# A change to a kernel

A Trainium2 kernel in raw Bass. Each change is traced through the code before it is run; then its result is given, and at the end why.

## The inputs

From the reference program:

~~~python
kernel_name = 'mk_decoder_postln_d1_seqx_r4_3a9f37'
~~~

The reference program's inputs, by name, type and shape:

~~~text
x: float32 [4, 512, 512]
ctx_2048: float32 [4, 512, 512]
L0_attn_Wq: float32 [512, 512]
L0_attn_Wkv_down: float32 [512, 128]
L0_attn_Wk_up: float32 [128, 512]
L0_attn_Wv_up: float32 [128, 512]
L0_xattn_W_qkv: float32 [1536, 512]
L0_xattn_W_o: float32 [512, 512]
L0_xattn_beta_q: float32 []
L0_xattn_beta_k: float32 []
L0_xattn_gate: float32 []
L0_xattn_log_tau: float32 []
L0_ffn_Wg: float32 [8, 512, 512]
L0_ffn_Wu: float32 [8, 512, 512]
L0_ffn_Wd: float32 [8, 512, 512]
L0_ffn_Ga: float32 [2, 512, 64]
L0_ffn_Gb: float32 [2, 64, 512]
L0_ffn_Ua: float32 [2, 512, 64]
L0_ffn_Ub: float32 [2, 64, 512]
L0_ffn_Da: float32 [2, 512, 64]
L0_ffn_Db: float32 [2, 64, 512]
L0_ffn_Wr: float32 [512, 8]
L0_ffn_temperature: float32 [1]
~~~

## The kernel

This version passes the check below. Parts that the changes do not touch are left out, as marked.

~~~python
import math
from contextlib import ExitStack
import numpy as np
import concourse.bass as bass
from concourse import mybir
from concourse.alu_op_type import AluOpType as ALU
ACT = mybir.ActivationFunctionType
AX = mybir.AxisListType.X
F32 = mybir.dt.float32
F16 = mybir.dt.float16
BF16 = mybir.dt.bfloat16
P = 128
B, S, D = 4, 512, 512
H, HD, NOPE = 16, 32, 8
ROPE = HD - NOPE
# ... lines 16 to 19 left out
TT = S // P
DT = D // P
FT = F // P
N = B * S
# ... lines 24 to 27 left out
SW = 64.0
# ... lines 29 to 33 left out
G = 4
TRI = sum((i + 1) * P for i in range(TT))
OFF = {4: 0, 3: 512, 1: 896, 2: 1024}
A_NEXT = ("xT", "c", "row", "rope", "rhi", "rlo", "v", "cat0", "bqn", "maxn", "mTn")
A_KIND = {"mTn": "mT"}
A_PER = {"xT": DT, "c": 1, "row": 2 * TT, "v": TT, "cat0": 2 * TT, "cat1": 2 * TT, "mT": H // G, "pv": H}
A_BANK = {"xT": (6, 7, 6, 7),
          "cat1": (6, 7, 6, 7, 7, 7, 6, 6),
          "row": (6, 7, 7, 7, 6, 7, 6, 7),
# ... lines 43 to 46 left out
          "cat0": (6, 7, 6, 6, 7, 7, 7, 6),
          "mTn": (6,)}
def steps(text):
    return [(k, int(i)) for k, i in (word.split(".") for word in text.split())]
A_PE = steps("""
    xT.0 xT.1 bk.0 bq.5 cat1.0 cat1.1 xT.2 xT.3 bk.1 cat1.2 bq.6 cat1.3 row.0 cat1.4 bk.2 cat1.5 c.0 pv.0 bq.7
    cat1.6 row.1 bk.3 cat1.7 row.2 mT.1 bq.8 pv.1 v.0 row.3 bk.4 bq.9 pv.2 row.4 bq.10 v.1 pv.3 bq.11 bk.5 v.2
    row.5 bq.12 row.6 bk.6 mT.2 pv.4 bq.13 row.7 bk.7 cat0.0 bq.14 cat0.1 pv.5 bk.8 cat0.2 pv.6 cat0.3 bk.9
    cat0.4 bq.15 pv.7 cat0.5 bk.10 pv.8 cat0.6 cat0.7 bk.11 mT.3 pv.9 bqn.0 bk.12 pv.10 bqn.1 bk.13 pv.11 bk.14
    pv.12 bqn.2 bk.15 pv.13 bqn.3 v.3 pv.14 mTn.0 bqn.4 pv.15
""")
A_ACT = steps("""
    xT.0 xT.1 exp.0 xT.2 xT.3 exp.1 hi.0 hi.1 row.0 exp.2 c.0 pv.0 hi.2 row.1 rhi.0 exp.3 row.2 rhi.1 pv.1 hi.3
    row.3 v.0 exp.4 rhi.2 hi.4 pv.2 row.4 rhi.3 v.1 ln.0 pv.3 v.2 row.5 exp.5 rhi.4 hi.5 row.6 rhi.5 exp.6 pv.4
    hi.6 row.7 exp.7 rhi.6 pv.5 hi.7 exp.8 pv.6 hi.8 rhi.7 exp.9 pv.7 hi.9 exp.10 pv.8 hi.10 exp.11 hi.11 pv.9
    exp.12 pv.10 hi.12 exp.13 pv.11 hi.13 exp.14 pv.12 hi.14 exp.15 pv.13 hi.15 v.3 pv.14 pv.15
""")
A_DVE = steps("""
    xT.0 xT.1 cat1.0 cat1.1 max.5 xT.2 xT.3 cat1.2 res.0 cat1.3 lo.0 cat1.4 max.6 cat1.5 res.1 c.0 lo.1 cat1.6
    max.7 cat1.7 res.2 mT.1 rlo.0 lo.2 max.8 lo.3 rlo.1 v.0 max.9 rlo.2 res.3 max.10 v.1 lo.4 rlo.3 max.11 v.2
    ln.0 max.12 rlo.4 mT.2 lo.5 max.13 lo.6 cat0.0 rlo.5 cat0.1 max.14 cat0.2 lo.7 comb.0 cat0.3 cat0.4 max.15
    lo.8 rlo.6 cat0.5 rlo.7 lo.9 cat0.6 cat0.7 lo.10 mT.3 maxn.0 lo.11 comb.1 lo.12 maxn.1 comb.2 lo.13 maxn.2
    lo.14 maxn.3 v.3 lo.15 mTn.0 maxn.4 comb.3
""")
A_POOL = steps("""
    lo.0 rope.0 lo.1 rope.1 lo.2 rope.2 rope.3 lo.3 rope.4 lo.4 rope.5 lo.5 rope.6 lo.6 rope.7 lo.7 lo.8 lo.9
# ... lines 73 to 89 stand in the diff
def own_part(seq, kinds):
    return [u for u in seq if u[0] not in kinds]
A_FIN = [("res", t) for t in range(TT)] + [("ln", 0)]
def _four(kind, *ts):
# ... lines 94 to 172 left out
    def __init__(self, eng, sem, base=0):
        self.eng, self.sem, self.base, self.n = eng, sem, base, 0
    def link(self, ins, wait=None):
# ... lines 176 to 181 left out
    def passed(self, wait=None):
        (wait or self.eng.wait_ge)(self.sem, self.base + self.n)
def decoder(nc, a):
    ctx = ExitStack()
    def sem(name):
        return ctx.enter_context(nc.semaphore(name))
    def sb(stack, name, shape, dt=F32):
        return stack.enter_context(nc.sbuf_tensor(name, shape, dt))
    with ctx:
        banks = ctx.enter_context(nc.psum_tensor("banks", [P, 8, 512], F32))
        max_ps = banks[:, 0:3, :].rearrange("p b n -> p (b n)")
        st_ps = banks[:, 3:6, :].rearrange("p b n -> p (b n)")
        resid = sb(ctx, "resid", [P, NT, D])
        identf = sb(ctx, "identf", [P, P])
        ident16 = sb(ctx, "ident16", [P, P], F16)
# ... lines 197 to 206 left out
        wr16 = sb(ctx, "wr16", [P, DT, 2 * E], F16)
        temp = sb(ctx, "temp", [P, 2])
        sa = ctx.enter_context(ExitStack())
        x_in = sb(sa, "x_in", [P, TT, D])
        xT = sb(sa, "xT", [P, 2, DT, S], F16)
        cT = sb(sa, "cT", [P, 2, S], F16)
        wq = sb(sa, "wq", [P, 2, DT, D], F16)
        wkvd = sb(sa, "wkvd", [P, 2, DT, LAT], F16)
        wku = sb(sa, "wku", [P, 2, D], F16)
        wvu = sb(sa, "wvu", [P, 2, D], F16)
        rows = sb(sa, "rows", [P, 4, H, HD])
        turn_a = sb(sa, "turn_a", [P, H, ROPE // 2, 2])
        turn_b = sb(sa, "turn_b", [P, H, ROPE // 2, 2])
        cossin = sb(sa, "cossin", [P, 2, TT, ROPE // 2, 2])
        cat = sb(sa, "cat", [P, 2 * TT, H, 3, HD], F16)
        vnext = sb(sa, "vnext", [P, H, TT, 66], F16)
        nm16 = sb(sa, "nm16", [P, TT, P], F16)
        own_small = sb(sa, "own_small", [P, H], F16)
        qcT = sb(sa, "qcT", [P, H, S], F16)
# ... lines 226 to 233 stand in the diff
        mask_kq = sb(sa, "mask_kq", [P, P], BF16)
        rsum = sb(sa, "rsum", [P, G, TT])
        x_res = sb(sa, "x_res", [P, TT, D])
        att = sb(sa, "att", [P, TT, D])
        raw_wq = pf[:, :, :].rearrange("p a n -> p (a n)")[:, 0:DT * D].rearrange("p (t n) -> p t n", t=DT)
        raw_osb = osb[:, :, :, :, :].rearrange("p a h t n -> p (a h t n)")
        raw_kvd = raw_osb[:, 0:DT * LAT].rearrange("p (t n) -> p t n", t=DT)
        raw_ku = raw_osb[:, 512:1024]
# ... lines 242 to 247 stand in the diff
        la_raw = qflat[:, 0:3072].bitcast(F32).rearrange("p (n t r) -> p n t r", n=6, t=4)
        laT = qflat[0:R, 3072:5120].rearrange("p (a h n) -> p a h n", a=2, h=2)
        lb_raw = kflat[:, 0:6144].bitcast(F32).rearrange("p (n d) -> p n d", n=6)
        lb16 = kflat[:, 6144:8192].rearrange("p (a h n) -> p a h n", a=2, h=2)
        sa.close()
# ... lines 253 to 255 left out
        cxT = sb(region, "cxT", [P, 2, DT, 512], F16)
        wqw = sb(region, "wqw", [P, 2, 4, D], F16)
        woT = sb(region, "woT", [P, 2, DT, D], F16)
        kq = sb(region, "kq", [P, 2, DT, 512], F16)
        x1row = sb(region, "x1row", [P, TT, D])
        x1T = sb(region, "x1T", [P, 2, 2, DT, P], F16)
        cw = sb(region, "cw", [P, 2, 4, D], F16)
# ... lines 263 to 269 left out
        attT = sb(region, "attT", [P, 2, 2, 4, P], F16)
        raw_q, raw_o = x1row, tsc
        region.close()
        w16 = [sb(ctx, f"w16_{m}", [P, 2, 2, 7, 2, P], F16) for m in range(2)]
        wd16 = sb(ctx, "wd16", [P, 2, 7, 2, 256], F16)
# ... lines 275 to 279 left out
        mid16 = sb(ctx, "mid16", [P, 3, 2, 7, 512], F16)
        msum = sb(ctx, "msum", [P, 4, 512])
        xc = sb(ctx, "xc", [P, PAIRS, 2, 8, 2, 512], F16)
# ... lines 283 to 293 left out
        own_rows = sem("own_rows")
        w_hi = sem("w_hi")
        w_lo = sem("w_lo")
# ... lines 297 to 299 left out
        a_hi = {k: sem(f"a_{k}_hi") for k in ("xT", "c", "v")}
# ... lines 301 to 310 left out
        exp_done = sem("exp_done")
        p_hi = sem("p_hi")
        p_lo_pool = sem("p_lo_pool")
        p_lo_dve = sem("p_lo_dve")
# ... lines 315 to 338 left out
        b_step = sem("b_step")
        b_var = sem("b_var")
        b_ln = sem("b_ln")
        b_rstd = sem("b_rstd")
        x2_written = sem("x2_written")
        x1_fetched = sem("x1_fetched")
        x2_kept = sem("x2_kept")
        la_loaded = [sem(f"la{n}_loaded") for n in range(6)]
        lb_loaded = [sem(f"lb{n}_loaded") for n in range(6)]
        wf_loaded = [sem(f"wf{n}_loaded") for n in range(6)]
        la_turned = sem("la_turned")
# ... lines 350 to 355 stand in the diff
        w_scaled = sem("w16_scaled")
        out_step = sem("out_step")
        xs_hi = sem("xs_hi")
        xs_lo = sem("xs_lo")
        xs_step = sem("xs_step")
        slice_loaded = [sem(f"slice{n}_loaded") for n in range(2)]
# ... lines 362 to 382 left out
        def a_bank(u):
            return banks[:, A_BANK[u[0]][u[1]], :]
# ... lines 385 to 388 left out
        def b_bank(u):
            return banks[:, B_BANK[u[0]][u[1]], :]
# ... lines 391 to 418 left out
        def x_blocks(b, half, cols):
            first = 2 * (b % 2)
            return xc[:, b // 2, half, first:first + 2, :, cols].rearrange("p b k n -> p (b k) n")
# ... lines 422 to 438 left out
        def slice_parts(q):
            e, m, f = SLICES[q]
            if m < 2:
                raw = stage[:, q % 2].rearrange("p (b k h n) -> p h b k n", b=2, k=2, h=2)
                sums = wsum[:, :, :].rearrange("p b (k n) -> p b k n", k=2)
                return [(w16[m][:, f, 1, 0:2], w16[m][:, f, 0, 0:2], raw[:, 0]),
                        (w16[m][:, f, 1, 2], w16[m][:, f, 0, 2], raw[:, 1, 1]),
                        (w16[m][:, f, 1, 3:7], w16[m][:, f, 0, 3:7], sums)]
            raw = stage[:, q % 2].rearrange("p (h n) -> p h n", h=2)
            return [(wd16[:, 1, 0:2, f], wd16[:, 0, 0:2, f], raw[:, :, 0:256]),
                    (wd16[:, 1, 2, f], wd16[:, 0, 2, f], raw[:, 1, 256:512]),
                    (wd16[:, 1, 3:7, f], wd16[:, 0, 3:7, f], wsum[:, :, :])]
        K3 = 3 * HD
# ... lines 452 to 455 left out
        def _(sp):
# ... lines 457 to 459 left out
            sp.dma_start(raw_wq, a["Wq"].rearrange("(t p) n -> p t n", p=P)).then_inc(w_loaded[0], 16)
            sp.dma_start(raw_kvd, a["Wkv"].rearrange("(t p) n -> p t n", p=P)).then_inc(w_loaded[1], 16)
            sp.dma_start(raw_ku, a["Wku"]).then_inc(w_loaded[2], 16)
            sp.dma_start(raw_vu, a["Wvu"]).then_inc(w_loaded[3], 16)
            sp.dma_start(cossin[:, :, :, :, :], a["cossin"]).then_inc(cossin_loaded, 16)
            for n in range(6):
                la, lb = (a[name][n // 3] for name in LORA[n % 3])
                sp.dma_start(la_raw[:, n], la.rearrange("(t p) r -> p t r", p=P)).then_inc(la_loaded[n], 16)
                sp.dma_start(lb_raw[:, n], lb).then_inc(lb_loaded[n], 16)
                if n % 2:
                    for k in (n - 1, n):
                        sp.dma_start(w_raw[k], a[WN[k % 3]][k // 3].rearrange("(t p) n -> p t n", p=P)).then_inc(wf_loaded[k], 16)
            sp.dma_start(wr_raw[:, :, :], a["Wr"].rearrange("(t p) e -> p t e", p=P)).then_inc(s_loaded, 16)
            for n, name in enumerate(("gate", "beta_q", "beta_k", "log_tau")):
                sp.dma_start(coef[:, n:n + 1], a[name].partition_broadcast(P)).then_inc(s_loaded, 16)
            sp.dma_start(temp[:, 0:1], a["temperature"].partition_broadcast(P)).then_inc(s_loaded, 16)
            def move_values(b, half):
                heads = slice(half * 8, half * 8 + 8)
                sp.wait_ge(a_ready["pv"], a_upto(b - 1, ("pv", half * 8 + 7)))
                sp.dma_start(vcat[:, heads], vnext[:, heads]).then_inc(v_moved[half], 16)
# ... lines 480 to 486 stand in the diff
            sp.wait_ge(cat_stored, 16)
# ... lines 488 to 494 stand in the diff
            load_x(x_res, 0, res_loaded)
            with sp.Fori(1, B - 1) as b:
                sp.wait_ge(a_ready["xT"], a_upto(b, ("xT", DT - 1)))
# ... lines 498 to 511 left out
            for half in range(2):
                sp.wait_ge(v_moved[half], B * 16 + FREE)
# ... lines 514 to 518 left out
            sp.wait_ge(st_ready, B * H + FREE)
# ... lines 520 to 554 left out
        def _(pool):
# ... lines 556 to 575 left out
                               pattern=[[1, P]], channel_multiplier=-1).then_inc(consts, 1)
            own_row = own_small[K3:K3 + G, :].rearrange("p (g j) -> p g j", j=G)
            pool.wait_ge(consts, 14)
            pool.memset(own_small[K3:K3 + G, :], 0.0).then_inc(own_rows, 1)
# ... lines 580 to 585 stand in the diff
                    if k == "rope":
                        n, t = nxt * (2 * TT) + i, i // 2
                        pool.wait_ge(a_drained["row"], a_upto(nxt, ("row", i)))
                        pool.wait_ge(roped, n * 4 + FREE)
                        pair = rows[:, i % 4, :, NOPE:HD].rearrange("p h (i two) -> p h i two", two=2)
                        for j, dst in ((0, turn_a), (1, turn_b)):
                            cs = cossin[:, j, t].unsqueeze(1).to_broadcast([P, H, ROPE // 2, 2])
                            nc.gpsimd.tensor_tensor(dst[:, :, :, :], pair, cs, ALU.mult).then_inc(roped, 1)
                        pool.wait_ge(roped, n * 4 + (2 + FREE))
                        half = NOPE + ROPE // 2
                        nc.gpsimd.tensor_tensor(rows[:, i % 4, :, NOPE:half], turn_a[:, :, :, 0], turn_a[:, :, :, 1],
                                                ALU.subtract).then_inc(roped, 1)
                        nc.gpsimd.tensor_tensor(rows[:, i % 4, :, half:HD], turn_b[:, :, :, 1], turn_b[:, :, :, 0],
                                                ALU.add).then_inc(roped, 1)
                    elif k == "lo":
                        pool.wait_ge(p_hi, b * H + (i + 1))
                        nc.gpsimd.tensor_tensor(plo[:, i % 2, 0:POOL_COLS], pf[:, i % 2, 0:POOL_COLS],
                                                phi[:, i % 2, 0:POOL_COLS], ALU.subtract).then_inc(p_lo_pool, 1)
# ... lines 604 to 614 left out
            def differences(p, k):
# ... lines 616 to 619 left out
                for j, blk in enumerate((0, 2, 3, 1)):
                    nc.gpsimd.tensor_tensor(xsum[:, j], xc[:, p, 0, blk, k], xc[:, p, 1, blk, k], ALU.add).then_inc(xs_step, 1)
# ... lines 622 to 634 left out
            def slice_blocks(q):
                m = SLICES[q][1]
                if m < 2:
                    raw = stage[:, q % 2].rearrange("p (t h n) -> p t h n", t=4, h=2)
                    a11, a12, a21, a22 = raw[:, 0:2, 0], raw[:, 2:4, 0], raw[:, 0:2, 1], raw[:, 2:4, 1]
                    sums = [wsum[:, j].rearrange("p (k n) -> p k n", k=2) for j in range(4)]
                else:
                    raw = stage[:, q % 2].rearrange("p (h n) -> p h n", h=2)
                    a11, a12, a21, a22 = raw[:, 0, 0:256], raw[:, 0, 256:512], raw[:, 1, 0:256], raw[:, 1, 256:512]
                    sums = [wsum[:, j] for j in range(4)]
                return a11, a12, a21, a22, sums
            def slice_sums(q):
# ... lines 647 to 653 left out
                if SLICES[q][1] < 2:
                    nc.gpsimd.tensor_tensor(s1, a21, a22, ALU.add).then_inc(ws_step, 1)
# ... lines 656 to 667 left out
            def early_lows(q):
                for k, (lo, hi, raw) in enumerate(slice_parts(q)):
                    pool.wait_ge(w_hi2, 3 * q + k + 1)
                    nc.gpsimd.tensor_tensor(lo, raw, hi, ALU.subtract).then_inc(w_early, 1)
# ... lines 672 to 695 left out
        def _(pe):
# ... lines 697 to 705 left out
            def heads(seq, b, nxt, earlier, first=0, end=None):
                for n, (k, i) in enumerate(seq[:end]):
# ... lines 708 to 723 left out
                    elif k == "c":
                        pe.wait_ge(w_lo, 2)
                        pe.wait_ge(a_drained["xT"], a_upto(own, ("xT", DT - 1)))
                        three(bank, lambda x, j: wkvd[:, x, j, :], lambda y, j: xT[:, y, j, :], DT, done)
                    elif k == "row":
                        ts = slice(i // 2 * P, (i // 2 + 1) * P)
                        if i == 0:
                            pe.wait_ge(w_lo, 1)
# ... lines 732 to 734 left out
                        else:
                            if i == 1:
                                pe.wait_ge(w_lo, 4)
# ... lines 738 to 743 left out
                    elif k in ("cat0", "cat1"):
                        pe.wait_ge(cat_lo, own * (2 * TT) + (i + 1 + FREE))
                        out = bank.bitcast(F16)
                        for j in range(8):
                            src = cat[:, i, (k == "cat1") * 8 + j].rearrange("p a n -> p (a n)")
                            mm = nc.tensor.transpose(out[0:K3, j * P:(j + 1) * P], src, ident16[:, :])
                        mm.then_inc(done, 1)
                    elif k in ("bq", "bqn"):
                        pe.wait_ge(max_done, (own * H + i) * 4 + FREE)
                        if k == "bqn" and i == 0:
                            pe.wait_ge(a_drained["cat0"], a_upto(own, ("cat0", 2 * TT - 1)))
                        if k == "bq" and i == 8:
                            pe.wait_ge(a_drained["cat1"], a_upto(own, ("cat1", 2 * TT - 1)))
                        for t in range(TT):
                            w = (t + 1) * P
                            o = OFF[t + 1]
                            nc.tensor.matmul(max_ps[:, o:o + w], qcT[0:K3, i, t * P:(t + 1) * P], kcT[0:K3, i, 0:w],
# ... lines 761 to 764 left out
                    elif k in ("mT", "mTn"):
                        pe.wait_ge(nm_ready, own * (H // G) + (i + 1 + FREE))
                        out = bank.bitcast(F16)
# ... lines 768 to 770 left out
                    elif k == "bk":
                        if i == 0:
                            pe.wait_ge(own_rows, 3)
                        if i % G == 0:
                            pe.wait_ge(a_drained["mT"], a_upto(own, ("mT", i // G)))
                        pe.wait_ge(exp_done, own * H + (i + FREE))
                        for t in range(TT):
                            w = S - t * P
                            o = OFF[TT - t]
                            nc.tensor.matmul(st_ps[:, o:o + w], kcT[0:K3 + G, i, t * P:(t + 1) * P],
                                             qcT[0:K3 + G, i, t * P:S], start=True, stop=False)
                            mm = nc.tensor.matmul(st_ps[:, o:o + P], identb[:, :], mask_kq[:, :], start=False, stop=True)
                        mm.then_inc(st_ready, 1)
                    elif k == "pv":
                        pe.wait_ge(p_lo_pool, own * H + (i + 1 + FREE))
                        pe.wait_ge(p_lo_dve, own * H + (i + 1 + FREE))
                        if i % 8 == 0:
                            pe.wait_ge(v_moved[i // 8], own * 16 + (16 + FREE))
                        for q in range(TT):
                            out = bank[:, q * 65:(q + 1) * 65]
                            for t in range(q + 1):
                                o = OFF[TT - t] + (q - t) * P
                                for x, w in enumerate((phi, plo)):
                                    mm = nc.tensor.matmul(out, w[:, i % 2, o:o + P], vcat[:, i, t, 0:65],
                                                          start=(t == 0 and x == 0), stop=(t == q and x == 1))
                        mm.then_inc(done, 1)
            def turn_factor(n):
                pe.wait_ge(la_loaded[n], 16)
                if n >= 2:
                    pe.wait_ge(lora_lo, 2 * (n - 1))
                for t in range(4):
                    mm = nc.tensor.transpose(banks[0:R, 4 + n % 2, t * P:(t + 1) * P], la_raw[:, n, t, :], identf[:, :])
                mm.then_inc(la_turned, 1)
            def low_rank(n):
                pe.wait_ge(lora_lo, 2 * (n + 1))
# ... lines 806 to 812 stand in the diff
                    turn_factor(u[1])
                elif u[0] == "fold":
                    low_rank(u[1])
                else:
# ... lines 817 to 823 stand in the diff
            pe.wait_ge(a_drained["mT"], a_upto(0, ("mT", 0)))
            with pe.Fori(0, B - 1) as b:
                heads(A_PE, b, b + 1, A_PE)
            heads(own_part(A_PE, A_NEXT), B - 1, B, A_PE)
            pe.wait_ge(max_done, B * H * 4 + FREE)
            pe.wait_ge(exp_done, B * H + FREE)
# ... lines 830 to 906 left out
            def product(out, l, r, k, start, stop):
# ... lines 908 to 945 left out
        def _(act):
            def scaled(out, in_, scale):
                return nc.scalar.activation(out, in_, ACT.Copy, scale=scale)
            act.wait_ge(consts, 14)
            def heads(seq, b, nxt):
                for k, i in seq:
# ... lines 952 to 954 left out
                    if k in ("xT", "c", "row", "v", "pv"):
                        act.wait_ge(a_ready[k], a_upto(own, u))
                    if k == "xT":
                        if i == 0:
                            act.wait_ge(a_ready["row"], a_upto(own - 1, ("row", 2 * TT - 2)))
                        scaled(xT[:, 0, i, :], a_bank(u), SX).then_inc(a_hi[k], 1)
                    elif k == "c":
                        act.wait_ge(a_ready["v"], a_upto(own - 1, ("v", TT - 1)))
                        scaled(cT[:, 0, :], a_bank(u), 1.0 / SW).then_inc(a_hi[k], 1)
                    elif k == "row":
                        act.wait_ge(cat_lo, own * (2 * TT) + (i - 3 + FREE))
                        scaled(rows[:, i % 4], a_bank(u).rearrange("p (h n) -> p h n", h=H), SQ / (SX * SW))\
                            .then_inc(a_drained[k], 1)
                    elif k == "v":
# ... lines 969 to 971 left out
                        scaled(vnext[:, :, i, 0:HD], a_bank(u).rearrange("p (h n) -> p h n", h=H), SV / (SX * SW))\
                            .then_inc(a_hi[k], 1)
                    elif k == "rhi":
# ... lines 975 to 977 left out
                        scaled(dst, rows[:, i % 4].unsqueeze(2).to_broadcast([P, H, 2, HD]), 1.0).then_inc(cat_hi, 1)
                    elif k == "exp":
                        g = own * H + i
# ... lines 981 to 983 left out
                        nc.scalar.activation(pf[:, i % 2, :], st_ps[:, 0:TRI], ACT.Exp,
                                             scale=1.0 / (SQ * SQ * math.sqrt(HD))).then_inc(exp_done, 1)
                    elif k == "hi":
                        g = own * H + i
                        act.wait_ge(exp_done, g + (1 + FREE))
                        act.wait_ge(a_ready["pv"], g + (FREE - 1))
                        scaled(phi[:, i % 2, :], pf[:, i % 2, :], 1.0).then_inc(p_hi, 1)
                    elif k == "pv":
                        if i % G == 0:
                            act.wait_ge(comb_done, own * (H // G) + (i // G - 1 + FREE))
                        scaled(osb[:, i // G % 2, i % G], a_bank(u)[:, 0:TT * 65].rearrange("p (t n) -> p t n", t=TT), 1.0)\
# ... lines 995 to 998 left out
                        act.wait_ge(ln_done, was + 1)
                        nc.scalar.activation(rstd[:, 0:TT], lnv[:, 0:TT], ACT.Exp, scale=-0.5).then_inc(rstd_ready, 1)
            heads(next_part(A_ACT, A_NEXT)[:DT], None, 0)
            for n, (w, raw) in enumerate(((wq, raw_wq), (wkvd, raw_kvd), (wku, raw_ku), (wvu, raw_vu))):
                act.wait_ge(w_loaded[n], 16)
                scaled(w[:, 0], raw, SW).then_inc(w_hi, 1)
            def factor_halves(n):
                act.wait_ge(lb_loaded[n], 16)
                if n >= 2:
                    act.wait_ge(lora_mm, 4 * (n - 1))
# ... lines 1009 to 1020 stand in the diff
            heads(own_part(A_ACT, ("res", "ln")), 0, 1)
            with act.Fori(1, B - 1) as b:
                heads(A_ACT, b, b + 1)
            last = own_part(A_ACT, A_NEXT)
            at = last.index(("hi", 13))
            heads(last[:at], B - 1, None)
            act.wait_ge(bq_loaded, 16)
            scaled(wqw[:, 0], raw_q[:, :, :], SW).then_inc(bw_hi, 1)
# ... lines 1029 to 1032 left out
            scaled(wr16[:, :, 0:E], wr_raw[:, :, :], SW).then_inc(wr_step, 1)
            def slice_scaled(q):
                act.wait_ge(slice_loaded[q % 2], 32 * (q // 2 + 1))
                scaled(stage[:, q % 2], stage[:, q % 2], SW).then_inc(w_scaled, 1)
            def slice_high(q):
                scale = SW
# ... lines 1039 to 1043 left out
                for k, (lo, hi, raw) in enumerate(slice_parts(q)):
                    if k == 2:
                        act.wait_ge(ws_step, 4 * (q + 1))
                    scaled(hi, raw, scale).then_inc(w_hi2, 1)
            def differences_high(p, k):
                act.wait_ge(xs_step, (2 * p + k + 1) * 8)
                scaled(xc[:, p, 0, 4:8, k], xsum[:, :, :], 1.0).then_inc(xs_hi, 1)
            def cross(seq, b, nxt):
                for k, t in seq:
                    u = (k, t)
                    own = nxt if k in B_NEXT else b
                    if k in COPIED:
                        dst, scale = {"cT": (cxT[:, 0, t, :], SX), "A": (kq[:, 0, t, :], 1.0 / SW), "CW": (cw[:, 0, t, :], 1.0 / SW)}[k]
# ... lines 1057 to 1061 left out
                        scaled(copy, b_bank(u), scale).then_inc(b_drained[k], 1)
# ... lines 1063 to 1070 left out
                        scaled(dst, copy, 1.0).then_inc(b_hi[k], 1)
                    elif k in ("xT", "aT", "x2", "wo"):
# ... lines 1073 to 1083 left out
                        scaled(dst, src, scale).then_inc(b_hi[k], 1)
# ... lines 1085 to 1118 left out
            scaled(rt[:, 0:2].rearrange("p a t e -> p t a e"), banks[:, 0, 0:NT * 16].rearrange("p (t a e) -> p t a e", t=NT, a=2),
                   1.0 / (SX * SW)).then_inc(r_act, 1)
# ... lines 1121 to 1133 left out
            def copy(r, name, x):
# ... lines 1135 to 1142 left out
                scaled(dst, banks[:, c_bank(part, x), :], 1.0).then_inc(c_copied, 1)
            def silu(out, in_):
                return nc.scalar.activation(out, in_, ACT.Silu, scale=1.0 / (SX * SW))
            def mid_high(v, name):
                act.wait_ge(mid_step, 8 * v + {"m11": 1, "m22": 2, "S3": 4, "S1": 5, "S2": 6, "m21": 7, "S4": 8}[name])
                scaled(mid16[:, v % 3, 0, MID_BLK[name]], mid_value(name), 1.0).then_inc(mid_hi, 1)
            late = None
            for r, (kind, n, f) in enumerate(C_ROUNDS):
# ... lines 1151 to 1173 left out
                silu(sil[:, :], banks[:, c_bank("D", 0), :]).then_inc(sil_ready, 1)
# ... lines 1175 to 1191 left out
                silu(sil[:, :], banks[:, c_bank("C", 0), :]).then_inc(sil_ready, 1)
# ... lines 1193 to 1196 left out
        def _(dve):
            ts_, tt_, stt = nc.vector.tensor_scalar, nc.vector.tensor_tensor, nc.vector.scalar_tensor_tensor
# ... lines 1199 to 1210 left out
            def heads(seq, b, nxt):
                for k, i in seq:
# ... lines 1213 to 1228 left out
                    elif k in ("cat0", "cat1"):
                        half = int(k == "cat1")
                        dve.wait_ge(a_ready[k], a_upto(own, u))
                        if i == 0:
                            dve.wait_ge(st_ready, (own - 1) * H + (8 * half + 8 + FREE))
# ... lines 1234 to 1236 left out
                    elif k in ("max", "maxn"):
                        g = own * H + i
                        if i % G == 0:
                            dve.wait_ge(nm_ready, own * (H // G) + (i // G + FREE))
# ... lines 1241 to 1245 left out
                        if i % G == G - 1:
                            dve.wait_ge(max_done, g * 4 + (4 + FREE))
                            dve.wait_ge(a_ready["mT"], own * (H // G) + (i // G + FREE))
                            ts_(nm16[:, :, K3:K3 + G], nmf[:, :, :], 1.0 / SNM, None, ALU.mult).then_inc(nm_ready, 1)
                    elif k in ("mT", "mTn"):
                        dve.wait_ge(a_ready["mT"], a_upto(own, u))
                        dve.wait_ge(st_ready, (own - 1) * H + (i * G + G + FREE))
                        src = a_bank(u).bitcast(F16)[K3:K3 + G, 0:S]
                        nc.vector.tensor_copy(qcT[K3:K3 + G, i * G:(i + 1) * G, :], src.unsqueeze(1).to_broadcast([G, G, S]))\
                            .then_inc(a_drained["mT"], 1)
                    elif k == "lo":
                        dve.wait_ge(p_hi, own * H + (i + 1))
                        tt_(plo[:, i % 2, POOL_COLS:TRI], pf[:, i % 2, POOL_COLS:TRI], phi[:, i % 2, POOL_COLS:TRI],
                            ALU.subtract).then_inc(p_lo_dve, 1)
                    elif k == "comb":
                        chain = Chain(dve, comb_step, own * (2 * H // G) + 2 * i)
                        dve.wait_ge(comb_done, own * (H // G) + (i + FREE))
                        dve.wait_ge(a_drained["pv"], a_upto(own, ("pv", i * G + G - 1)))
                        src = osb[:, i % 2]
                        o4 = att[:, :, i * P:(i + 1) * P].rearrange("p t (h n) -> p h t n", h=G)
                        chain.link(nc.vector.reciprocal(rsum[:, :, :], src[:, :, :, 64]))
                        chain.link(tt_(o4, src[:, :, :, 0:HD], src[:, :, :, HD:2 * HD], ALU.add))
                        tt_(o4, o4, rsum[:, :, :].unsqueeze(3).to_broadcast([P, G, TT, HD]), ALU.mult).then_inc(comb_done, 1)
                    elif k == "res":
                        was = b - 1
                        chain = Chain(dve, norm_step, was * A_NORM + i)
                        dve.wait_ge(comb_done, b * (H // G) + FREE)
                        dve.wait_ge(res_loaded, was * 16 + 16)
                        row = resid[:, was * TT + i, :]
                        stt(out=row, in0=att[:, i, :], scalar=1.0 / SV, in1=x_res[:, i, :], op0=ALU.mult, op1=ALU.add)\
                            .then_inc(res_read, 1)
                        wait_apart(res_read, was * TT + (i + 1 + FREE))
                        chain.link(nc.vector.bn_stats(stats[:, i, :], row), wait_apart)
                        nc.vector.bn_aggr(mv[:, i, :], stats[:, i, :]).then_inc(var_ready, 1)
                    elif k == "ln":
# ... lines 1281 to 1284 left out
                        for t in range(TT):
                            row = resid[:, was * TT + t, :]
                            ts_(row, row, mv[:, t, 0:1], rstd[:, t:t + 1], ALU.subtract, ALU.mult).then_inc(x1_written, 1)
                        assert chain.n == A_NORM - TT, chain.n
            heads(next_part(A_DVE, A_NEXT)[:DT], None, 0)
            for n, (w, raw) in enumerate(((wq, raw_wq), (wkvd, raw_kvd), (wku, raw_ku), (wvu, raw_vu))):
                dve.wait_ge(w_hi, n + 1)
                if len(raw.shape) == 3:
                    low(w[:, 1].rearrange("p t n -> p (t n)"), raw.rearrange("p t n -> p (t n)"),
                        w[:, 0].rearrange("p t n -> p (t n)"), SW).then_inc(w_lo, 1)
                else:
                    low(w[:, 1], raw, w[:, 0], SW).then_inc(w_lo, 1)
            def factor_lows(n):
                dve.wait_ge(lora_hi, 2 * n + 1)
                low(lb16[:, n % 2, 1, :], lb_raw[:, n], lb16[:, n % 2, 0, :], SW).then_inc(lora_lo, 1)
                dve.wait_ge(lora_hi, 2 * n + 2)
                low(laT[:, n % 2, 1, :], banks[0:R, 4 + n % 2, :], laT[:, n % 2, 0, :], SW).then_inc(lora_lo, 1)
            def turn_row(i):
# ... lines 1303 to 1305 left out
                dve.wait_ge(a_drained["row"], a_upto(0, ("row", i)))
                dve.wait_ge(roped, i * 4 + FREE)
                pair = rows[:, i % 4, :, NOPE:HD].rearrange("p h (i two) -> p h i two", two=2)
                for j, dst in ((0, turn_a), (1, turn_b)):
                    cs = cossin[:, j, t].unsqueeze(1).to_broadcast([P, H, ROPE // 2, 2])
                    tt_(dst[:, :, :, :], pair, cs, ALU.mult).then_inc(roped, 1)
                dve.wait_ge(roped, i * 4 + (2 + FREE))
# ... lines 1313 to 1331 stand in the diff
            dve.wait_ge(fold_stored, 5 * 16)
            heads(own_part(A_DVE, ("res", "ln")), 0, 1)
            with dve.Fori(1, B - 1) as b:
                heads(A_DVE, b, b + 1)
# ... lines 1336 to 1339 left out
            low(wqw[:, 1].rearrange("p t n -> p (t n)"), raw_q[:, :, :].rearrange("p t n -> p (t n)"),
                wqw[:, 0].rearrange("p t n -> p (t n)"), SW).then_inc(bw_lo, 1)
# ... lines 1342 to 1345 left out
            chain.link(ts_(coef[:, 4:5], coef[:, 4:5], 1.0, None, ALU.add))
            chain.link(nc.vector.reciprocal(coef[:, 4:5], coef[:, 4:5]))
            chain.link(ts_(coef[:, 6:7], coef[:, 4:5], -1.0, 1.0, ALU.mult, ALU.add))
            chain.link(tt_(coef[:, 6:7], coef[:, 6:7], coef[:, 2:3], ALU.mult))
            chain.link(stt(out=coef[:, 6:7], in0=coef[:, 4:5], scalar=coef[:, 1:2], in1=coef[:, 6:7], op0=ALU.mult, op1=ALU.add))
            chain.link(ts_(coef[:, 6:7], coef[:, 6:7], D ** -0.5, 1.0 / (SX * SX), ALU.mult, ALU.mult))
            chain.link(tt_(coef[:, 7:8], coef[:, 6:7], coef[:, 5:6], ALU.mult))
            assert chain.n == COEF_STEPS
            dve.wait_ge(wr_step, 1)
            low(wr16[:, :, E:2 * E], wr_raw[:, :, :], wr16[:, :, 0:E], SW).then_inc(wr_step, 1)
            def top_k(t0, b):
# ... lines 1357 to 1364 left out
                for j in range(2):
                    steps_of[j].passed()
                    ts_(small[:, t0 + j, 0:1], top8[:, j, 0, 0:1], -1.0, None, ALU.mult).then_inc(neg_ready, 1)
# ... lines 1368 to 1376 left out
                for j in range(2):
# ... lines 1378 to 1381 left out
                    stt(out=attf[:, t, :], in0=tsc[:, t, :], scalar=kth, in1=ex[:, t % 2, :], op0=ALU.is_ge,
                        op1=ALU.mult, accum_out=small[:, t, 2:3]).then_inc(att_ready, 1)
            def cross(seq, b, nxt):
                chain = None if b is None else Chain(dve, b_step, b * B_STEPS)
                for k, t in seq:
# ... lines 1387 to 1398 left out
                    elif k == "norm":
# ... lines 1400 to 1406 left out
                        row = x2row[:, t, :]
                        stt(out=row, in0=b_bank(("out", t)), scalar=sm[:, 3:4], in1=resid[:, b * TT + t, :], op0=ALU.mult,
                            op1=ALU.add).then_inc(b_drained["out"], 1)
                        wait_apart(b_drained["out"], upto(b, ("out", t)))
                        chain.link(nc.vector.bn_stats(stats[:, t, :], row), wait_apart)
                        nc.vector.bn_aggr(mv[:, t, :], stats[:, t, :]).then_inc(b_var, 1)
                    elif k == "ln":
                        dve.wait_ge(b_rstd, b + 1)
                        refine(chain, 0, TT)
                        for i in range(TT):
                            row = x2row[:, i, :]
                            ts_(row, row, mv[:, i, 0:1], rstd[:, i:i + 1], ALU.subtract, ALU.mult).then_inc(x2_written, 1)
# ... lines 1419 to 1428 left out
            tt_(dve_tmp, rt[:, 0], rt[:, 1], ALU.add).then_inc(wr_step, 1)
# ... lines 1430 to 1483 left out
            def final_norm(p):
                dve.wait_ge(f_rstd, p + 1)
                refine(final, 0, 2 * TT)
                for t in range(2 * TT):
                    row = resid[:, p * 2 * TT + t, :]
                    ts_(row, row, mv[:, t, 0:1], rstd[:, t:t + 1], ALU.subtract, ALU.mult).then_inc(y_ready, 1)
            def slice_low(q):
                for k, (lo, hi, raw) in enumerate(slice_parts(q)):
                    dve.wait_ge(w_hi2, 3 * q + k + 1)
                    low(lo, raw, hi, SW).then_inc(w_late, 1)
            def add_saved(r, x, saved, name):
# ... lines 1495 to 1499 left out
                tt_(saved, banks[:, k, :], saved, ALU.add).then_inc(c_sum, 1)
            def hidden(r, v):
# ... lines 1502 to 1514 left out
                stt(out=m11[:, :], in0=banks[:, d1, :], scalar=up, in1=sil[:, :], op0=ALU.mult, op1=ALU.mult).then_inc(mid_step, 1)
# ... lines 1516 to 1521 left out
                stt(out=s5[1], in0=s5[1], scalar=up, in1=s5[0], op0=ALU.mult, op1=ALU.mult).then_inc(mid_step, 1)
                sums_done(4)
                dve.wait_ge(sil_ready, 4 * v + 3)
                stt(out=s2[1], in0=s2[1], scalar=up, in1=s2[0], op0=ALU.mult, op1=ALU.mult).then_inc(mid_step, 1)
# ... lines 1526 to 1529 left out
                tt_(mid_value("S1"), s2[1], s5[1], ALU.add).then_inc(mid_step, 1)
# ... lines 1531 to 1536 left out
                stt(out=m21[:, :], in0=banks[:, c1, :], scalar=up, in1=sil[:, :], op0=ALU.mult, op1=ALU.mult).then_inc(mid_step, 1)
# ... lines 1538 to 1540 left out
            def add(r, n):
                e, p = n // 2, n % 2
                def weighed(i, j, x, value):
                    for t in range(2):
                        row = (2 * p + i) * TT + 2 * x + t
# ... lines 1546 to 1619 left out
~~~

## The check

Each version is built for the chip and then run in the instruction-level simulator with its race detector on. The run must end, and the outputs must be finite and agree with the reference within bounds. A version can fail by a data race, a semaphore race, a deadlock, NaN or inf, wrong values, a read of memory that it has not written, or a refusal by the build. The simulator fills memory that was never written with NaN and refuses most reads of bytes that still belong to an earlier tile.

## Change 1, to the kernel above

~~~diff
--- before.py
+++ after.py
@@ -73,17 +73,16 @@
     lo.10 lo.11 lo.12 lo.13 lo.14 lo.15
 """)
 A_START_PE = steps("""
-    xT.0 xT.1 xT.2 xT.3 turn.0 turn.1 row.0 c.0 row.1 fold.0 row.2 v.0 row.3 turn.2 fold.1 row.4 v.1 turn.3 fold.2 v.2
-    row.5 turn.4 fold.3 row.6 turn.5 fold.4 row.7 fold.5
+    xT.0 xT.1 xT.2 xT.3 turn.0 turn.1 row.0 c.0 fold.0 row.1 row.2 turn.2 v.0 row.3 fold.1 turn.3 row.4 v.1 fold.2 turn.4 row.5
+    v.2 row.6 fold.3 turn.5 row.7 fold.4 fold.5
 """)
 A_START_ACT = steps("""
-    fold.0 fold.1 row.0 c.0 row.1 rhi.0 row.2 rhi.1 row.3 v.0 fold.2 rhi.2 row.4 rhi.3 v.1 fold.3 v.2 row.5 rhi.4 fold.4
-    row.6 rhi.5 fold.5 row.7 rhi.6 rhi.7 v.3
+    half.0 half.1 row.0 c.0 row.1 rhi.0 fold.0 row.2 rhi.1 half.2 row.3 v.0 fold.1 rhi.2 row.4 half.3 rhi.3 v.1 fold.2 row.5 v.2
+    half.4 rhi.4 fold.3 row.6 half.5 rhi.5 row.7 rhi.6 fold.4 rhi.7 fold.5 v.3
 """)
 A_START_DVE = steps("""
-    half.0 half.1 rope.0 c.0 rope.1 rlo.0 fold.0 v.0 rope.2 rlo.1 half.2 rope.3 rlo.2 fold.1 v.1 rope.4 rlo.3 half.3 fold.2
-    v.2 rope.5 rlo.4 half.4 fold.3 rope.6 rlo.5 half.5 fold.4 rope.7 fold.5 cat0.0 rlo.6 cat0.1 cat0.2 cat0.3 rlo.7 cat0.4
-    cat0.5 cat0.6 cat0.7 maxn.0 maxn.1 maxn.2 maxn.3 v.3 mTn.0 maxn.4
+    half.0 half.1 rope.0 c.0 rope.1 rlo.0 half.2 v.0 rope.2 rlo.1 rope.3 rlo.2 half.3 v.1 rope.4 rlo.3 half.4
+    v.2 rope.5 rlo.4 rope.6 rlo.5 half.5 rope.7 cat0.0 rlo.6 cat0.1 cat0.2 cat0.3 rlo.7 cat0.4 cat0.5 cat0.6 cat0.7 maxn.0 maxn.1 maxn.2 maxn.3 v.3 mTn.0 maxn.4
 """)
 def next_part(seq, kinds):
     return [u for u in seq if u[0] in kinds]
@@ -226,8 +225,8 @@
         kcT = sb(sa, "kcT", [P, H, S], F16)
         vcat = sb(sa, "vcat", [P, H, TT, 66], F16)
         pf = sb(sa, "pf", [P, 2, TRI])
-        phi = sb(sa, "phi", [P, 2, TRI], F16)
-        plo = sb(sa, "plo", [P, 2, TRI], F16)
+        low_high = sb(sa, "low_high", [P, 4, TRI], F16)
+        phi, plo = low_high[:, 0:2], low_high[:, 2:4]
         osb = sb(sa, "osb", [P, 2, G, TT, 65])
         nmf = sb(sa, "nmf", [P, TT, G])
         mask_qk = sb(sa, "mask_qk", [P, P], BF16)
@@ -242,6 +241,7 @@
         raw_vu = raw_osb[:, 1024:1536]
         w_top = sb(sa, "w_top", [P, 3, 4, 512])
         w_cat = vcat[:, :, :, :].rearrange("p h t n -> p (h t n)").bitcast(F32)[:, 0:2048].rearrange("p (t n) -> p t n", t=4)
+        product = [raw.rearrange("p a n -> p (a n)")[:, 0:2048].rearrange("p (t n) -> p t n", t=4) for raw in (pf[:, :, :], low_high[:, :, :].bitcast(F32))]
         w_raw = [w_cat, w_top[:, 0], w_top[:, 1], w_top[:, 2], x_res[:, :, :], att[:, :, :]]
         qflat = qcT[:, :, :].rearrange("p h s -> p (h s)")
         kflat = kcT[0:R, :, :].rearrange("p h s -> p (h s)")
@@ -350,6 +350,7 @@
         lora_hi = sem("lora_hi")
         lora_lo = sem("lora_lo")
         lora_mm = sem("lora_mm")
+        lora_out = sem("lora_out")
         lora_added = sem("lora_added")
         cat_stored = sem("cat_stored")
         fold_stored = sem("fold_stored")
@@ -480,7 +481,7 @@
             sp.wait_ge(a_ready["xT"], a_upto(0, ("xT", DT - 1)))
             load_x(x_in, 1, x_loaded)
             def store_fold(n):
-                sp.wait_ge(lora_added, 4 * (n + 1))
+                sp.wait_ge(lora_added, n + 1)
                 sp.dma_start(w_fold[n // 3, n % 3].rearrange("(t p) n -> p t n", p=P), w_raw[n])\
                     .then_inc(fold_stored if n else cat_stored, 16)
             store_fold(0)
@@ -488,7 +489,7 @@
             sp.wait_ge(a_drained["v"], a_upto(0, ("v", TT - 1)))
             move_values(0, 0)
             move_values(0, 1)
-            for n in (5, 4, 1, 2, 3):
+            for n in range(1, 6):
                 store_fold(n)
             sp.wait_ge(fold_stored, 5 * 16)
             sp.wait_ge(res_read, FREE)
@@ -580,6 +581,13 @@
             pool.wait_ge(own_rows, 1)
             pool.affine_select(out=own_row, in_=own_row, compare_op=ALU.not_equal, fill=SNM, base=0,
                                pattern=[[0, H // G], [-1, G]], channel_multiplier=1).then_inc(own_rows, 1)
+            pool.wait_ge(own_rows, 2)
+            nc.gpsimd.tensor_copy(kcT[K3:K3 + G, :, :], own_small[K3:K3 + G, :].unsqueeze(2).to_broadcast([G, H, S])).then_inc(own_rows, 1)
+            pool.wait_ge(own_rows, 3)
+            for n in range(6):
+                pool.wait_ge(wf_loaded[n], 16)
+                pool.wait_ge(lora_out, 4 * (n + 1))
+                nc.gpsimd.tensor_tensor(w_raw[n], w_raw[n], product[n % 2], ALU.add).then_inc(lora_added, 1)
             pool.wait_ge(cossin_loaded, 16)
             def heads(seq, b, nxt):
                 for k, i in seq:
@@ -806,7 +814,7 @@
                 for t in range(4):
                     ts = slice(t * P, (t + 1) * P)
                     if n:
-                        pe.wait_ge(lora_added, 4 * (n - 1) + t + 1)
+                        pe.wait_ge(lora_out, 4 * (n - 1) + t + 1)
                     three(banks[:, t, :], lambda x, i: laT[:, n % 2, x, ts], lambda y, i: lb16[:, n % 2, y, :], 1, lora_mm)
             for u in A_START_PE:
                 if u[0] == "turn":
@@ -817,7 +825,7 @@
                     at = next_part(A_PE, A_NEXT).index(u)
                     heads(next_part(A_PE, A_NEXT), None, 0, [], at, at + 1)
             at = next_part(A_PE, A_NEXT).index(("cat0", 0))
-            pe.wait_ge(lora_added, 24)
+            pe.wait_ge(lora_out, 24)
             heads(next_part(A_PE, A_NEXT), None, 0, [], at)
             for k in ("xT", "c", "row", "v", "cat0"):
                 pe.wait_ge(a_drained[k], a_upto(0, (k, A_PER[k] - 1)))
@@ -1009,12 +1017,18 @@
                 scaled(lb16[:, n % 2, 0, :], lb_raw[:, n], SW).then_inc(lora_hi, 1)
                 act.wait_ge(la_turned, n + 1)
                 scaled(laT[:, n % 2, 0, :], banks[0:R, 4 + n % 2, :], SW).then_inc(lora_hi, 1)
-            act.wait_ge(own_rows, 2)
-            scaled(kcT[K3:K3 + G, :, :], own_small[K3:K3 + G, :].unsqueeze(2).to_broadcast([G, H, S]), 1.0).then_inc(own_rows, 1)
+            def move_product(n):
+                if n == 0:
+                    act.wait_ge(w_lo, 4)
+                elif n >= 2:
+                    act.wait_ge(lora_added, n - 1)
+                for t in range(4):
+                    act.wait_ge(lora_mm, 4 * n + t + 1)
+                    scaled(product[n % 2][:, t], banks[:, t, :], 1.0 / (SW * SW)).then_inc(lora_out, 1)
             for u in A_START_ACT:
                 if u[0] == "fold":
-                    if u[1] == 2:
-                        act.wait_ge(w_lo, 4)
+                    move_product(u[1])
+                elif u[0] == "half":
                     factor_halves(u[1])
                 else:
                     heads([u], None, 0)
@@ -1313,19 +1327,11 @@
                 half = NOPE + ROPE // 2
                 tt_(rows[:, i % 4, :, NOPE:half], turn_a[:, :, :, 0], turn_a[:, :, :, 1], ALU.subtract).then_inc(roped, 1)
                 tt_(rows[:, i % 4, :, half:HD], turn_b[:, :, :, 1], turn_b[:, :, :, 0], ALU.add).then_inc(roped, 1)
-            def add_product(n):
-                dve.wait_ge(wf_loaded[n], 16)
-                for t in range(4):
-                    dve.wait_ge(lora_mm, 4 * n + t + 1)
-                    stt(out=w_raw[n][:, t], in0=banks[:, t, :], scalar=1.0 / (SW * SW), in1=w_raw[n][:, t],
-                        op0=ALU.mult, op1=ALU.add).then_inc(lora_added, 1)
             for u in A_START_DVE:
                 if u[0] == "rope":
                     turn_row(u[1])
                 elif u[0] == "half":
                     factor_lows(u[1])
-                elif u[0] == "fold":
-                    add_product(u[1])
                 else:
                     heads([u], None, 0)
             dve.wait_ge(cat_stored, 16)
~~~

### Trace

1. The hunks, in order.
- A_START_* lists: ACT gains `half.n` (factor halves) and `fold.n` becomes a product move. DVE loses `fold.n`. PE is reordered.
- SBUF: `phi` and `plo` become halves of `low_high` [P,4,1280] F16, the same bytes in total.
- `product[0]` is the first 2048 fp32 of `pf`. `product[1]` is the first 2048 fp32 of `low_high`.
- New semaphore `lora_out`, 4 per factor. `lora_added` now counts 1 per factor.
- SP: `store_fold` waits `n + 1` and runs in order 1..5.
- Pool: copies `own_small` into `kcT[96:100]`, then does six adds `w_raw[n] += product[n % 2]`.
- PE: bank reuse and the wait before `cat0` now use `lora_out`.
- ACT: `move_product` evacuates banks 0-3. The `own_rows` copy and the `w_lo` wait before half 2 leave.
- DVE: `add_product` is removed.

2. Shapes. TRI = 128+256+384+512 = 1280. `pf` has 2560 fp32 per partition, so 0:2048 fits. `low_high` has 5120 F16, so its bitcast is [P,4,640] = 2560 fp32, and 0:2048 fits. `raw_wq` is the same `pf` range. The later `def product(...)` is local to the PE function, so it does not shadow the list that ACT and Pool use. No growth in SBUF.

3. Operands. The Pool adds touch `w_raw` and `product`, all SBUF; the Trainium skill's PSUM page bars GpSimd from PSUM, and the products in banks 0-3 are read only by ACT. Pool's `tensor_copy` at partitions 96..99 reads bytes written by memset and `affine_select`, waited with `own_rows` 2. PE's `own_rows, 3` is still met. Closed.

4. Does ACT overwrite `raw_wq` too early? `if n == 0: act.wait_ge(w_lo, 4)` follows all four DVE lows that read the raw weights. Closed by that line.

5. Deadlock check by hand.
- n=0: ACT runs half.0, half.1, row.0, c.0, row.1. PE issues row.1 after fold.0, which needs only lora_lo 2. ACT fold.0 raises `lora_out` to 4.
- half.2 needs lora_mm 4 and la_turned 3. PE turn.2 comes after row.2, which needs no half.2. Good.
- PE fold.1 waits lora_out 1..4. ACT fold.1 comes after row.3 and v.0, both issued by PE before fold.1. Good.
- Middle: PE row.4 follows turn.3 (lora_lo 4). ACT half.3 needs lora_mm 8 and la_turned 4. PE fold.2 needs lora_lo 6, given by DVE half.2. ACT fold.2 waits lora_added 1, which needs wf_loaded[0] and lora_out 4.
- half.4 on ACT follows v.2; PE v.2 follows row.5 and turn.4. DVE half.4 precedes its v.2, and the ACT half.4 it needs does not wait for DVE v.2 on any printed line.
- Last: PE turn.5 follows fold.3, which needs lora_out 12 and lora_lo 8. ACT half.5 needs lora_mm 16. PE fold.5 needs lora_lo 12 and lora_out 17..20. ACT fold.5 waits lora_added 4. Pool adds wait only for loads SP issued earlier and `lora_out`.
No cycle appears.

6. PSUM reuse. PE group n, quarter t, waits `lora_out, 4 * (n - 1) + t + 1`, an increment attached to the ACT read of bank t. `bqn` overwrites banks 0-2 after `pe.wait_ge(lora_out, 24)`. Closed.

7. Reuse of `product` inside the fold. For n=2, ACT waits lora_added 1, so the Pool read of product[0] for n=0 is done. For n=5 it waits 4, so adds 0..3 are done. Closed within the six moves.

8. What closes the last two products? Pool add 4 reads product[0] = `pf`, and add 5 reads product[1] = `low_high`. After the fold, ACT `exp.0` writes `pf[:, 0, :]`, the first 1280 floats of product[0], and `hi.0` writes `phi[:, 0, :]`, the head of product[1]. Must ACT see lora_added 5 and 6 first?
- ACT's own last wait on that semaphore is 4, at fold.5.
- `exp.0` depends on scores from PE `bk.0`. Its waits at lines 981-983 are left out; for g=0 the reuse counters of the `pf` slot would be at their initial FREE level.
- PE `bk.0` waits `own_rows, 3` (before the adds), `a_drained["mT"]` and `exp_done` at FREE. PE reaches it after `lora_out, 24`, which ACT raises, not Pool.
- `a_drained["mT"]` for mTn.0 comes from DVE inside A_START_DVE, before DVE's `cat_stored` and `fold_stored, 5 * 16` waits. It needs cat0, bqn.0-3 and the maxima; ropes there are done by DVE's `turn_row`, so Pool's adds 4 and 5 are not in the chain.

9. Could PE be held through another path? A_PE begins xT.0 xT.1 bk.0. The x for batch 1 is loaded by SP before `store_fold(0)`. The banks those transposes use were drained in the start. `v_moved` is first waited at pv.0, after bk.0. SP's `fold_stored` wait guards `x_res` and comes after the batch 1 load. ACT's xT.0 waits `a_ready["row"]` of batch 0, from PE. None carries lora_added 5.

10. Before the change, PE waited `lora_added, 24`, and neither `pf` nor `phi` held products. The DVE wait on fold_stored did not have to guard exp. Now the readers are on Pool and the writer on ACT; separate engines synchronise only through semaphores, as the Trainium skill's architecture page says.

11. `hi.0` waits `exp_done` 1 and `a_ready["pv"]` at FREE - 1, so it too has no link to Pool add 5. Pool's own `lo.0` is behind the adds in program order but waits for `p_hi`, so it orders nothing for ACT.

12. Other uses. `w_raw[4]` = `x_res` and `w_raw[5]` = `att` are rewritten only after fold_stored, by SP and DVE. `vcat` is refilled by `move_values` after `cat_stored`. `store_fold(n)` waits `lora_added, n + 1`, which follows in-order completion reports from Pool's adds for one chain; the adds are elementwise over equal shapes.

13. Weighing. The start schedule appears to run through and the arithmetic is the same. The fault is a write after read: ACT exp.0 into `pf` against Pool add 4, and hi.0 into `low_high` against add 5. In time the adds probably finish earlier, since cat0 and the maxima lie between, so values would likely be right. No printed wait orders the accesses, so the detector is expected to report it. Left-out lines 981-983 are the remaining doubt.

Verdict before the run: it fails with a data race (chance of passing: 32 in 100).

### Result

The version failed with a data race.

~~~text
RaceCondition: Single-core race (core 0)
WRITE(pf) without proper synchronization with prior op READ(pf) which is Pool instruction #27, but this WRITE is only synchronized with Pool instructions through #26.
Prior Instruction I-434 :  PL TensorTensor wait:S[lora_out]>=20 out=[dt.float32@x_res_set:[[2048, 128], [1, 2048]]] in=[dt.float32@x_res_set:[[2048, 128], [1, 2048]], dt.float32@pf_set:[[2560, 128], [1, 2048]]] op=AluOpType.add  update:S[lora_added]++1
Current Instruction I-11809 : ACT Activation wait:S[p_lo_dve]>=15 out=[dt.float32@pf_set:[[2560, 128], [1, 1280]]] in=[dt.float32@banks_set+1536:[[4096, 128], [1, 1280]], 0, 0.011048543456039804, 0] func=ActivationFunctionType.Exp  update:S[exp_done]++1
~~~

## Trying a fix

Step 8 found it: Pool #27 (I-434, `lora_out` 20) is add 4 reading `pf`; I-11809 is ACT `exp.0`. ACT last waited `lora_added` 4. Waiting for 6 before its `heads` also protects `low_high`, which `hi.0` writes while add 5 may read.

~~~diff
--- before.py
+++ after.py
@@ -1033,4 +1033,5 @@
                 else:
                     heads([u], None, 0)
+            act.wait_ge(lora_added, 6)
             heads(own_part(A_ACT, ("res", "ln")), 0, 1)
             with act.Fori(1, B - 1) as b:
~~~

`lora_added` reaches 6 only after adds 4 and 5, so `exp.0` and `hi.0` follow both reads; the `plo` writers follow through `p_hi`. Deadlock is unlikely: ACT has already raised `lora_out` to 24, and the `wf_loaded` loads need nothing later from ACT. No space or count changes. The main risk is a second race that this message hid, in the reordered start lists or through a left-out line. Chance of passing: 87 in 100.

The patched version passed the check.

The run confirms that with `act.wait_ge(lora_added, 6)` the check passes; the patched version was not run on a chip. It cures the fault. The wait stands before `xT.0` and `xT.1`, which touch neither buffer, so their overlap with adds 4 and 5 is given up; before `exp.0` would likely do. The cause's "which `hi.0` writes while add 5 may read" is likely false: bank order probably holds `hi.0`, through a left-out wait.

## Why change 1 failed

The deciding rule is in the Trainium skill's architecture page: engines run in parallel and synchronize only through semaphores. Before the change DVE added straight from PSUM, so no product lay in `pf`; its earlier reads, as `raw_wq`, were covered by ACT's `w_lo` wait before the factor halves of n = 2. The hazard is real on a chip too, though timing may often hide it (not run).

The trace in hindsight. The forecast was right, for the right cause: step 8 decided it, with steps 9 and 10.

Step 11's "no link to Pool add 5" is likely false. ACT runs `xT.2` before `hi.0`. PE puts `xT.2` in bank 6 after `cat1.0`, which DVE drains only after `fold_stored` reaches 80, and the store of n = 5 waits `lora_added` 6. The PE bank wait is left out, so this stays likely; step 13 repeats the claim for `hi.0`. The message names only the `pf` pair, so the runs do not show a race on `low_high`.

The result settles the doubt about lines 981-983: the message counts all waits before the Exp and finds it ordered only after Pool #26, so no left-out wait covers add 4. The wait shown on the Exp is `p_lo_dve`. Step 5 also rested partly on left-out bank waits; the patched version ran to its end without a deadlock.

To carry over. When a double-buffered scratch is laid over buffers of a later phase and its reader runs on another engine than the later writer, check that the first later write to each buffer is ordered after the last read of it, by a wait of its own or through waits on other engines. The reuse wait inside the loop stops short of the last two reads.
